# A change to a kernel

A Trainium2 kernel in raw Bass. Each change is traced through the code before it is run; then its result is given, and at the end why.

## The inputs

From the reference program:

~~~python
kernel_name = 'mk_vit_tower_d1_tok_img768_r4_a4e7ed'
~~~

The reference program's inputs, by name, type and shape:

~~~text
x: float32 [16, 3, 64, 64]
L0_tok_W0: float32 [64, 48]
L0_tok_b0: float32 [64]
L0_tok_W1: float32 [64, 192]
L0_tok_b1: float32 [64]
L0_tok_W2: float32 [64, 768]
L0_tok_b2: float32 [64]
L0_tok_Wf: float32 [192, 192]
L0_tok_bf: float32 [192]
L0_tok_idx0: int32 [4096]
L0_tok_idx1: int32 [1024]
L0_tok_idx2: int32 [256]
L0_attn_w_qkv: float32 [192, 576]
L0_attn_w_out: float32 [192, 192]
L0_attn_b_out: float32 [192]
L0_attn_ln_g: float32 [192]
L0_attn_ln_b: float32 [192]
L0_ffn_Wr: float32 [16, 192]
L0_ffn_W1: float32 [16, 192, 768]
L0_ffn_b1: float32 [16, 768]
L0_ffn_W2: float32 [16, 768, 192]
L0_ffn_b2: float32 [16, 192]
~~~

## The kernel

This version passes the check below. Parts that the changes do not touch are left out, as marked.

~~~python
import concourse.bass as bass
from concourse import mybir
from contextlib import ExitStack
def vit_tower(nc, x0, x1, x2, w0t, w1t, w2t, b012, wft, bf, idx0, idx1, idx2, w_qkv, w_out, b_out, ln_g, ln_b,
              wrt, ew1, eb1, ew2, eb2, c_ident, c_tri, c_interp1, c_interp2, c_iota, out):
    fp32, bf16, i32 = mybir.dt.float32, mybir.dt.bfloat16, mybir.dt.int32
    ALU, ACT, AX = mybir.AluOpType, mybir.ActivationFunctionType, mybir.AxisListType
    ds = bass.ds
    P = 128
    B, T, E = out.shape
    TT = T // P
    NT = B * TT
    GP = 16
    C0, C1, C2 = (a.shape[1] // B for a in (x0, x1, x2))
    T1, T2 = idx1.shape[0] // GP, idx2.shape[0] // GP
    EM = w0t.shape[1]
    KH = E // 2
    HD, HEADS = 16, E // 16
    U, HU = 4, HEADS // 4
    HH = HEADS // 2
    NPART = 3
# ... lines 22 to 28 stand in the diff
    PAIRS = TOPK * NT
    NTILE = PAIRS + NE - 1
    CG = 8
    EPS = 1e-5
    SCALE = 1.0 / HD ** 0.5
# ... lines 34 to 39 stand in the diff
    ctx = ExitStack()
    with ctx:
        def sb(name, shape, dt=fp32):
            return ctx.enter_context(nc.sbuf_tensor(name, shape, dt))
        def ps(name, shape):
# ... lines 45 to 48 left out
        ident16 = sb("ident16", [P, P], bf16)
        tri = sb("tri", [P, P])
        tri16 = sb("tri16", [P, P], bf16)
        ones16 = sb("ones16", [P, P], bf16)
# ... lines 53 to 68 stand in the diff
        bout_b = sb("bout_b", [P, E])
        lng_b = sb("lng_b", [P, E])
        lnb_b = sb("lnb_b", [P, E])
        i0 = sb("i0", [P, TT, GP], i32)
        i1 = sb("i1", [P, T1 * GP // P], i32)
        i2 = sb("i2", [P, T2 * GP // P], i32)
        n_shared, n_pixels = 17800, 5840
        shared = sb("shared", [P, n_shared])
        pixels = sb("pixels", [P, n_pixels])
        def carve(memory, size):
            at = [0]
            def part(shape, dt=fp32):
                n = 1
                for d in shape[1:]:
                    n *= d
                if dt == bf16:
                    n //= 2
                a = memory[0:shape[0], at[0]:at[0] + n]
                at[0] += n
                assert at[0] <= size
                if dt != fp32:
                    a = a.bitcast(dt)
                names = "abcd"[:len(shape) - 1]
                if len(shape) == 2:
                    return a
                return a.rearrange(f"p ({' '.join(names)}) -> p {' '.join(names)}",
                                   **dict(zip(names[1:], shape[2:])))
            return part
        early_pixels = carve(pixels, n_pixels)
        g2 = early_pixels([P, T2 * GP // P, B * C2])
# ... lines 99 to 110 stand in the diff
        rs1 = sb("rs1", [P, TT])
        var1 = sb("var1", [P, TT])
        xn1 = sb("xn1", [P, TT, E])
        x1T = sb("x1T", [KH, 2, T])
        early = carve(shared, n_shared)
        qk = early([KH, 2, NPART, 2, T], bf16)
        qkr = [early([KH, 2 * T]) for which in range(2)]
        qs = [early([KM, HEADS, T], bf16) for p in range(2)]
        ks = [early([KM, HEADS, T], bf16) for p in range(2)]
        v = [sb(f"v{p}", [P, TT, HEADS, 2 * HD]) for p in range(2)]
        negmax = sb("negmax", [P, TT, HEADS])
        nmr = sb("nmr", [P, 2, TT, HH])
# ... lines 123 to 128 stand in the diff
        onT = sb("onT", [KH, 2 * T])
        yb = sb("yb", [P, TT, E])
        st2 = sb("st2", [P, TT, 6])
        mv2 = sb("mv2", [P, TT, 2])
        rs2 = sb("rs2", [P, TT])
        var2 = sb("var2", [P, TT])
        yn = sb("yn", [P, TT, E])
        yg = sb("yg", [P, TT, E])
        yl = sb("yl", [P, TT, E])
# ... lines 138 to 141 left out
        xrow = sb("xrow", [P, NT, E])
        x2T = sb("x2T", [KH, 2 * T])
        lg = sb("lg", [P, NT, NE])
        x2c = sb("x2c", [P, TT, E])
        padrow = sb("padrow", [P, E])
        tokid_i = sb("tokid_i", [P, NT], i32)
        padid_i = sb("padid_i", [P, NTILE], i32)
        late = carve(shared, n_shared)
        onehot = carve(pixels, n_pixels)
# ... lines 151 to 185 left out
        w2b = [late([P, FC, E]) for p in range(2)]
        b2b = [late([P, E]) for p in range(2)]
        NB = 4
        xt = [late([P, E]) for b in range(NB)]
# ... lines 190 to 195 left out
        ysum = [late([P, E]) for b in range(NB)]
        CT, NC = 4, NT // 4
        pair1 = carve(shared, n_shared)([P, NT, E])
        BK = ps("BK", [P, 8, 512])
        S, ST, M0, M1 = BK[:, 0:HU, :], BK[:, HU:2 * HU, :], BK[:, 6, :], BK[:, 7, :]
# ... lines 201 to 219 stand in the diff
            step(-1, 1, True, True, False, False, False)
            step(0, 0, True, True, True, False, False)
            step(1, 1, True, True, True, True, False)
            step(2, 0, True, True, True, True, True)
            with eng.Fori(1, B // 2 - 2) as k:
                step(2 * k + 1, 1, True, True, True, True, True)
                step(2 * k + 2, 0, True, True, True, True, True)
            step(B - 3, (B - 3) % 2, True, True, True, True, True)
            step(B - 2, (B - 2) % 2, False, True, True, True, True)
            step(B - 1, (B - 1) % 2, False, False, True, True, True)
            step(B, B % 2, False, False, False, True, True)
            step(B + 1, (B + 1) % 2, False, False, False, False, True)
        def apart(eng):
            eng.wait_ge(s["ld_const"], n_const)
        def more(n):
            return not isinstance(n, int) or n + 1 < B
        def half(i, p):
            return (i - p) // 2
        def wait_prev(eng, which, count):
            if not (isinstance(count, int) and count <= 0):
                eng.wait_ge(which, count)
        def tile_at(k, n):
            return k + n // 4, n % 4
        def moe_loads(sp):
            sp.wait_ge(s["r_tab"], 1)
            def expert(t):
                return sp.value_load(tab[0:1, ds(t, 1)], min_val=0, max_val=NE - 1)
            def fresh(t):
                if isinstance(t, int) and t < 2:
                    return None
                return sp.value_load(r_new[0:1, ds(t, 1)], min_val=0, max_val=1)
            def first(t, p):
                e, new = expert(t), fresh(t)
                wait_prev(sp, s["m_s1"], t - 1)
                sp.dma_start(w1b[p][0:KH, :, :], ew1[ds(e, 1), :, :].rearrange("a (c p) f -> p (a c) f", p=KH),
                             cond=new) \
                    .then_inc(s[f"m_wa{p}"], 16)
                sp.dma_start(w1b[p][KH:KH + 1, 1, :], eb1[ds(e, 1), :], cond=new).then_inc(s[f"m_wa{p}"], 16)
            def second(t, p):
                e, new = expert(t), fresh(t)
                wait_prev(sp, s["m_s2"], t - 1)
                sp.dma_start(w2b[p][:, :, :], ew2[ds(e, 1), :, :].rearrange("a (c p) d -> p (a c) d", p=P),
# ... lines 262 to 264 left out
                sp.dma_start(b2b[p][:, :], eb2[ds(e, 1), :].rearrange("a d -> (a d)").partition_broadcast(P),
# ... lines 266 to 278 left out
            for c in range(NC):
                at = slice(c * CT, (c + 1) * CT)
# ... lines 281 to 288 left out
        def moe_tensor(pe):
            pe.wait_ge(s["r_cnt"], 1)
            f = r_cnt[:, :, :].rearrange("p t e -> p (t e)")
            nc.tensor.matmul(M0, tri16[:, :], f, start=True, stop=True).then_inc(s["pe_rank"], 1)
            nc.tensor.matmul(M1, ones16[:, :], f, start=True, stop=True).then_inc(s["pe_tot"], 1)
# ... lines 294 to 356 left out
        def moe_vector(dve):
# ... lines 358 to 367 left out
            dve.wait_ge(s["dve_lg"], B)
# ... lines 369 to 384 left out
            V.tensor_tensor(r_cnt[:, :, :], r_hot[0][:, :, :], r_hot[1][:, :, :], ALU.add).then_inc(s["r_cnt"], 1)
# ... lines 386 to 420 left out
            for c in range(PAIRS // CG):
                b, at = c % 2, slice(c * CG, (c + 1) * CG)
# ... lines 423 to 453 left out
            def biased(q, r):
# ... lines 455 to 458 left out
                V.tensor_tensor(ysum[r][:, :], Y[p], b2b[p][:, :], ALU.add).then_inc(s["m_y"], 1)
# ... lines 460 to 470 left out
            for c in range(NC):
                dve.wait_ge(s[f"ld_p{c}"], 32)
                for k, rows in ((0, xrow), (1, pair1)):
                    for t in range(c * CT, (c + 1) * CT):
                        last = V.scalar_tensor_tensor(hr[:, t, :], rows[:, t, :], r_gate[k][:, t:t + 1], hr[:, t, :],
                                                      ALU.mult, ALU.add)
# ... lines 477 to 479 left out
        def moe_gpsimd(pool):
            tok = r_id[:, :, :].rearrange("p k t -> p (k t)")
            for c in range(PAIRS // CG):
# ... lines 483 to 485 left out
                nc.gpsimd.tensor_tensor(oh_v[c % 2][:, :, :], oh_hi[c % 2][:, :, :],
                                        tok[:, c * CG:(c + 1) * CG].unsqueeze(2).to_broadcast([P, CG, NTILE]),
                                        ALU.mult).then_inc(s["oh_id"], 1)
            pool.wait_ge(s["r_meta"], 2)
            pool.wait_ge(s["ld_pad"], 16)
            pool.wait_ge(s["st_x2"], 16)
            def rows(t):
# ... lines 493 to 501 left out
            for t in range(NB):
                rows(t)
            for t in range(NTILE):
                if t + NB < NTILE:
                    rows(t + NB)
                place(t)
        @block.sync
        def _(sp):
            sp.dma_start(i0[:, :, :], idx0.rearrange("(c p g) -> p c g", c=TT, g=GP)).then_inc(s["ld_idx0"], 16)
            sp.dma_start(i2[:, :], idx2.rearrange("(p c) -> p c", p=P)).then_inc(s["ld_idx2"], 16)
# ... lines 512 to 521 stand in the diff
                (bout_b[:, :], b_out.partition_broadcast(P)), (lng_b[:, :], ln_g.partition_broadcast(P)),
                (lnb_b[:, :], ln_b.partition_broadcast(P)),
# ... lines 524 to 532 stand in the diff
                sp.wait_ge(s["act_nmT"], 2 * i + v + 1)
                sp.dma_start(qs[p][KS:KM, v * HH:(v + 1) * HH, :], nmT[:, v, :]).then_inc(s[f"ld_mx{v}"], 16)
            def st_qk(n, p, which):
                apart(sp)
                sp.wait_ge(s["pool_k3" if which else "pool_q3"], n + 1)
                sp.dma_start(qk_d[p, which].rearrange("b (c r) t -> r b c t", r=KH), qk[:, which, :, :, :]) \
                    .then_inc(s[f"st_qk{p}"], 16)
            def ld_qk(p, m, which):
                sp.wait_ge(s[f"st_qk{p}"], 32 * m + 16 * which + 16)
                src = qk_d[p, which]
                if which:
                    for at, part in enumerate(KPART):
                        sp.dma_start(ks[p][at * HD:(at + 1) * HD, :, :],
                                     src[part].rearrange("(d h) t -> d h t", d=HD)).then_inc(s[f"ld_qk{p}"], 16)
                    return
                at = 0
                for nq in range(NPART, 0, -1):
# ... lines 550 to 559 stand in the diff
                    a_mx(i, p, 0)
                if tb:
                    m = half(n, q)
                    st_qk(n, q, 0)
                    ld_qk(q, m, 0)
                    st_qk(n, q, 1)
                if att:
# ... lines 567 to 576 stand in the diff
            sp.dma_start(g1_d.rearrange("(p c) n -> p c n", p=P), g1r[:, :, :]).then_inc(s["st_g1"], 16)
# ... lines 578 to 584 stand in the diff
            moe_loads(sp)
# ... lines 586 to 627 stand in the diff
                for c in range(2):
                    for t in range(TT):
                        last = transpose(M0[0:KH, (c * TT + t) * P:(c * TT + t + 1) * P],
                                         xn1[:, t, c * KH:(c + 1) * KH], P)
                last.then_inc(s["pe_x1T"], 1)
            def f_qk(n, which, free, done):
                pe.wait_ge(free, n + 1)
                for h in range(2):
                    at = which * E + h * KH
                    for c in range(2):
                        last = nc.tensor.matmul(M0[0:KH, h * T:(h + 1) * T], wqkv[:, c, at:at + KH], x1T[:, c, :],
                                                start=(c == 0), stop=(c == 1))
                last.then_inc(done, 1)
            def f_v(n):
                pe.wait_ge(s["dve_k"], n + 1)
                for t in range(TT):
                    for c in range(2):
                        last = nc.tensor.matmul(M0[:, t * E:(t + 1) * E], x1T[:, c, t * P:(t + 1) * P],
                                                wqkv[:, c, 2 * E:3 * E], start=(c == 0), stop=(c == 1))
                last.then_inc(s["pe_v"], 1)
            def a_s(i, p, u):
                if u == 0:
                    pe.wait_ge(s[f"ld_qk{p}"], N_QK * half(i, p) + N_QK)
                wait_prev(pe, s["dve_max"], U * i + u)
                for t in range(TT):
                    for a in range(HU):
                        h = HU * u + a
                        last = nc.tensor.matmul(S[:, a, t * T:(t + 1) * T], qs[p][0:KS, h, t * P:(t + 1) * P],
                                                ks[p][0:KS, h, :], start=True, stop=True)
                last.then_inc(s["pe_s"], 1)
            def a_nmT(i, v):
# ... lines 659 to 663 left out
                last.then_inc(s["pe_nmT"], 1)
            def a_st(i, p, u):
                if u % 2 == 0:
                    pe.wait_ge(s[f"ld_mx{u // 2}"], 16 * (i + 1))
                wait_prev(pe, s["act_exp"], U * i + u)
                for t in range(TT):
                    for a in range(HU):
                        h = HU * u + a
                        last = nc.tensor.matmul(ST[:, a, t * T:(t + 1) * T], ks[p][:, h, t * P:(t + 1) * P],
                                                qs[p][:, h, :], start=True, stop=True)
                last.then_inc(s["pe_st"], 1)
            def a_pv(i, p, u):
                if u == 0:
                    pe.wait_ge(s["act_v"], i + 1)
                pe.wait_ge(s["act_exp"], U * i + u + 1)
                for t in range(TT):
                    for a in range(HU):
                        last = nc.tensor.matmul(M1[32 * a:32 * a + 32, 0:T], v[p][:, t, HU * u + a, :],
                                                pT[u % 2][:, a, t * T:(t + 1) * T],
                                                start=(t == 0), stop=(t == TT - 1))
                last.then_inc(s["pe_pv"], 1)
            def b_oT(j, t):
                if t == 0:
                    pe.wait_ge(s["act_oT"], U * j + U)
# ... lines 688 to 691 left out
                last.then_inc(s["pe_oT"], 1)
            def b_onT(j):
# ... lines 694 to 699 left out
                last.then_inc(s["pe_onT"], 1)
            def b_y(j):
                pe.wait_ge(s["act_onT"], j + 1)
                for t in range(TT):
                    for c in range(2):
                        last = nc.tensor.matmul(M1[:, t * E:(t + 1) * E],
                                                onT[:, (c * TT + t) * P:(c * TT + t + 1) * P], wo[:, c, :],
                                                start=(c == 0), stop=(c == 1))
                last.then_inc(s["pe_yat"], 1)
            def b_x2T(j):
# ... lines 710 to 714 left out
                last.then_inc(s["pe_x2T"], 1)
            def b_lg(j):
# ... lines 717 to 722 left out
                last.then_inc(s["pe_lg"], 1)
            def step(i, p, ta, tb, att, clo, fin):
                n2, n, j, j2 = i + 2, i + 1, i - 1, i - 2
                if att:
                    a_s(i, p, 0)
                if clo:
                    pe.wait_ge(s["act_oT"], U * j + 3)
# ... lines 730 to 734 left out
                if att:
# ... lines 736 to 738 left out
                if tb:
                    f_qk(n, 0, s["act_x1T"], s["pe_q"])
                if att:
# ... lines 742 to 745 left out
                if tb:
                    f_qk(n, 1, s["dve_q"], s["pe_k"])
                if att:
                    a_s(i, p, 3)
                if clo:
                    if att:
                        pe.wait_ge(s["act_nmT"], 2 * i + 1)
                    b_onT(j)
                if att:
                    a_st(i, p, 0)
# ... lines 756 to 762 stand in the diff
                if att:
                    pe.wait_ge(s["dve_yb"], j + 1) if clo else pe.wait_ge(s["act_nmT"], 2 * i + 1)
                    a_nmT(i, 1)
                    a_st(i, p, 1)
                if ta:
# ... lines 768 to 784 stand in the diff
                    elif clo:
                        pe.wait_ge(s["dve_yb"], j + 1)
                    b_x2T(j2)
                if att:
                    a_st(i, p, 2)
                if ta:
                    f_h(n2)
                if fin:
                    b_lg(j2)
                if att:
# ... lines 795 to 821 stand in the diff
                nc.scalar.activation(x1T[:, :, :].rearrange("p c t -> p (c t)"), M0[0:KH, :], ACT.Copy) \
                    .then_inc(s["act_x1T"], 1)
            def f_qk(n, p, which, scale, ready, done):
                act.wait_ge(ready, n + 1)
                if which == 0:
                    wait_prev(act, s[f"st_qk{1 - p}"], 32 * half(n + 1, 1 - p))
                nc.scalar.activation(qk[:, which, 0, :, :].rearrange("p h t -> p (h t)"), M0[0:KH, :], ACT.Copy,
                                     scale=scale).then_inc(done, 1)
            def f_qk2(n, which, ready, done):
                act.wait_ge(ready, n + 1)
                nc.scalar.activation(qk[:, which, 1, :, :].rearrange("p h t -> p (h t)"), qkr[which][:, :], ACT.Copy) \
                    .then_inc(done, 1)
            def f_v(n, p):
                act.wait_ge(s["pe_v"], n + 1)
                wait_prev(act, s["pe_pv"], U * (n - 1))
                nc.scalar.activation(v[p][:, :, :, 0:HD],
                                     M0[:, 0:TT * E].rearrange("p (t h d) -> p t h d", t=TT, d=HD), ACT.Copy) \
                    .then_inc(s["act_v"], 1)
            def a_nmT(i, v):
                act.wait_ge(s["pe_nmT"], 2 * i + v + 1)
                nc.scalar.activation(nmT[:, v, :], M1[0:NPART * HH, 0:T], ACT.Copy).then_inc(s["act_nmT"], 1)
            def a_exp(i, u):
                act.wait_ge(s["pe_st"], U * i + u + 1)
                wait_prev(act, s["pe_pv"], U * i + u - 1)
                nc.scalar.activation(pT[u % 2][:, :, :], ST[:, :, :], ACT.Exp).then_inc(s["act_exp"], 1)
            def a_oT(i, u):
                act.wait_ge(s["pe_pv"], U * i + u + 1)
                if u == 0:
                    wait_prev(act, s["pe_oT"], TT * i)
                nc.scalar.activation(oT[:, u, :], M1[0:HU * 32, 0:T], ACT.Copy).then_inc(s["act_oT"], 1)
            def b_onT(j):
                act.wait_ge(s["pe_onT"], j + 1)
                wait_prev(act, s["pe_yat"], j)
                nc.scalar.activation(onT[:, :], M1[0:KH, :], ACT.Copy).then_inc(s["act_onT"], 1)
            def b_x2T(j):
                act.wait_ge(s["pe_x2T"], j + 1)
                wait_prev(act, s["pe_lg"], j)
                nc.scalar.activation(x2T[:, :], M1[0:KH, :], ACT.Copy).then_inc(s["act_x2T"], 1)
            def step(i, p, ta, tb, att, clo, fin):
                n2, n, j, j2 = i + 2, i + 1, i - 1, i - 2
                if clo:
                    a_oT(j, 3)
                if tb:
                    f_x1T(n)
                    f_qk(n, 1 - p, 0, SCALE, s["pe_q"], s["act_q"])
                if att:
                    a_nmT(i, 0)
                if tb:
                    f_qk2(n, 0, s["dve_q"], s["act_q2"])
                    f_qk(n, 1 - p, 1, 1.0, s["pe_k"], s["act_k"])
# ... lines 872 to 875 left out
                if att:
# ... lines 877 to 879 left out
                if att:
                    a_nmT(i, 1)
                    a_exp(i, 1)
                if ta:
# ... lines 884 to 918 stand in the diff
                last.then_inc(done_st, 1)
                apart(dve)
                dve.wait_ge(done_st, n + 1)
                for t in range(TT):
                    last = nc.vector.bn_aggr(mv[:, t, :], st[:, t, :])
                last.then_inc(done_mv, 1)
            def normalize(dst, src, mv, rs):
                for t in range(TT):
                    last = nc.vector.tensor_scalar(dst(t), src(t), mv[:, t, 0:1], rs[:, t:t + 1],
                                                   ALU.subtract, ALU.mult)
                return last
# ... lines 930 to 936 stand in the diff
                dve.wait_ge(s["dve_h"], n + 1)
                wait_prev(dve, s["pool_rs1"], n)
                norm_stats(lambda t: hr[:, ds(TT * n + t, 1), :].rearrange("p a e -> p (a e)"),
                           st1, mv1, s["dve_st1"], s["dve_mv1"], n)
            def f_x1(n):
                dve.wait_ge(s["pool_rs1"], n + 1)
                wait_prev(dve, s["pe_x1T"], n)
                normalize(lambda t: xn1[:, t, :], lambda t: hr[:, ds(TT * n + t, 1), :].rearrange("p a e -> p (a e)"),
                          mv1, rs1).then_inc(s["dve_x1"], 1)
            def f_qk(n, which, scale, ready, done):
                dve.wait_ge(ready, n + 1)
                nc.vector.scalar_tensor_tensor(qkr[which][:, :], M0[0:KH, :], scale,
                                               qk[:, which, 0, :, :].rearrange("p h t -> p (h t)"),
                                               ALU.mult, ALU.subtract).then_inc(done, 1)
            def a_max(i, u):
                dve.wait_ge(s["pe_s"], U * i + u + 1)
# ... lines 953 to 957 left out
            def b_on(j, t):
                dve.wait_ge(s["pe_oT"], TT * j + t + 1)
                if t == 0:
                    wait_prev(dve, s["pe_onT"], j)
# ... lines 962 to 964 left out
                nc.vector.tensor_tensor(on[:, t, :, :], m[:, :, 0:HD],
                                        rden[:, t, :].unsqueeze(2).to_broadcast([P, HEADS, HD]), ALU.mult) \
                    .then_inc(s["dve_on"], 1)
            def b_yb(j):
                dve.wait_ge(s["pe_yat"], j + 1)
                nc.vector.tensor_tensor(yb[:, :, :], M1[:, 0:TT * E].rearrange("p (t e) -> p t e", e=E),
                                        bout_b[:, :].unsqueeze(1).to_broadcast([P, TT, E]), ALU.add) \
# ... lines 972 to 976 left out
            def b_yn(j):
                dve.wait_ge(s["pool_rs2"], j + 1)
                wait_prev(dve, s["pool_h2"], j)
                normalize(lambda t: yn[:, t, :], lambda t: yb[:, t, :], mv2, rs2).then_inc(s["dve_yn"], 1)
            def b_stats(j):
                apart(dve)
                dve.wait_ge(s["pool_h2"], j + 1)
                wait_prev(dve, s["pool_rs3"], j)
                norm_stats(lambda t: hr[:, ds(TT * j + t, 1), :].rearrange("p a e -> p (a e)"),
                           st3, mv3, s["dve_st3"], s["dve_mv3"], j)
            def b_x2(j):
                dve.wait_ge(s["pool_rs3"], j + 1)
                wait_prev(dve, s["pool_r"], j)
                wait_prev(dve, s["pe_x2T"], j)
                normalize(lambda t: x2c[:, t, :], lambda t: hr[:, ds(TT * j + t, 1), :].rearrange("p a e -> p (a e)"),
                          mv3, rs3).then_inc(s["dve_x2"], 1)
            def b_lg(j):
                dve.wait_ge(s["pe_lg"], j + 1)
                nc.vector.tensor_copy(lg[:, ds(TT * j, TT), :], M1[:, 0:TT * NE].rearrange("p (t e) -> p t e", e=NE)) \
                    .then_inc(s["dve_lg"], 1)
            def step(i, p, ta, tb, att, clo, fin):
                n2, n, j, j2 = i + 2, i + 1, i - 1, i - 2
# ... lines 999 to 1006 left out
                if tb:
                    f_qk(n, 0, SCALE, s["act_q"], s["dve_q"])
                if att:
                    a_max(i, 2)
                if tb:
                    f_qk(n, 1, 1.0, s["act_k"], s["dve_k"])
                if att:
# ... lines 1014 to 1022 left out
                if ta:
                    f_h(n2)
                if fin:
                    b_lg(j2)
                if ta:
                    f_hst(n2)
                if clo:
                    b_stats(j)
                if ta:
                    f_x1(n2)
# ... lines 1033 to 1035 left out
        def _(pool):
            nc.gpsimd.memset(mhalf[:, :], -0.5)
            nc.gpsimd.memset(epsc[:, :], EPS)
            nc.gpsimd.memset(padrow[:, :], 0.0).then_inc(s["pool_init"], 1)
            pool.wait_ge(s["pool_init"], 1)
            nc.gpsimd.iota(padid_i[:, :], [[P, NTILE]], base=FIRST + NTOK + 1, channel_multiplier=1) \
                .then_inc(s["pool_init"], 1)
            nc.gpsimd.iota(tokid_i[:, :], [[1, NT]], base=1, channel_multiplier=NT).then_inc(s["pool_init"], 1)
            pool.wait_ge(s["ld_idx2"], 16)
            for c in range(T2 * GP // P):
                nc.gpsimd.indirect_dma_start(g2[:, c, :], None, x2,
                                             bass.IndirectOffsetOnAxis(i2[:, c:c + 1], 0)).then_inc(s["ga2"], 16)
            pool.wait_ge(s["ld_idx1"], 16)
            for c in range(T1 * GP // P):
                nc.gpsimd.indirect_dma_start(g1r[:, c, :], None, x1,
                                             bass.IndirectOffsetOnAxis(i1[:, c:c + 1], 0)).then_inc(s["ga1"], 16)
            pool.wait_ge(s["ld_idx0"], 16)
            for c in range(TT):
                for g in range(GP):
                    nc.gpsimd.indirect_dma_start(g0[:, c, g, :], None, x0,
                                                 bass.IndirectOffsetOnAxis(i0[:, c, g:g + 1], 0)) \
                        .then_inc(s["ga0"], 16)
            pool.wait_ge(s["ga0"], 16 * TT * GP)
            pool.wait_ge(s["ld_g1"], 16)
# ... lines 1060 to 1066 stand in the diff
            def rsqrt(rs, mv, var, ready, free, added, done, n):
                pool.wait_ge(ready, n + 1)
                wait_prev(pool, free, n)
                nc.gpsimd.tensor_tensor(var[:, :], mv[:, :, 1], epsc[:, :], ALU.add).then_inc(added, 1)
# ... lines 1071 to 1077 left out
            def a_nm(i, v):
                pool.wait_ge(s["dve_max"], U * i + 2 * v + 2)
                wait_prev(pool, s["pe_nmT"], 2 * i)
                m, rest, at = negmax[:, :, v * HH:(v + 1) * HH], nmr[:, v, :, :], NPART * (2 * i + v)
                one = ones[:, 0:TT * HH].rearrange("p (t h) -> p t h", t=TT)
                nc.gpsimd.tensor_tensor(nm[:, v, :, 0, :], m, one, ALU.mult).then_inc(s["pool_nmp"], 1)
                pool.wait_ge(s["pool_nmp"], at + 1)
                nc.gpsimd.tensor_tensor(rest, m, nm[:, v, :, 0, :], ALU.subtract).then_inc(s["pool_nmp"], 1)
                pool.wait_ge(s["pool_nmp"], at + 2)
                nc.gpsimd.tensor_tensor(nm[:, v, :, 1, :], rest, one, ALU.mult).then_inc(s["pool_nmp"], 1)
                pool.wait_ge(s["pool_nmp"], at + 3)
                nc.gpsimd.tensor_tensor(nm[:, v, :, 2, :], rest, nm[:, v, :, 1, :], ALU.subtract) \
                    .then_inc(s["pool_nm"], 1)
            def step(i, p, ta, tb, att, clo, fin):
                n2, n, j, j2 = i + 2, i + 1, i - 1, i - 2
                if att:
# ... lines 1094 to 1096 left out
                if att:
# ... lines 1098 to 1100 left out
                if clo:
                    hj = hr[:, ds(TT * j, TT), :]
                    rsqrt(rs2, mv2, var2, s["dve_mv2"], s["dve_yn"], s["pool_var2"], s["pool_rs2"], j)
                    pool.wait_ge(s["dve_yn"], j + 1)
                    nc.gpsimd.tensor_tensor(yg[:, :, :], yn[:, :, :], lng_b[:, :].unsqueeze(1).to_broadcast([P, TT, E]),
                                            ALU.mult).then_inc(s["pool_ln"], 1)
                    pool.wait_ge(s["pool_ln"], 2 * j + 1)
                    nc.gpsimd.tensor_tensor(yl[:, :, :], yg[:, :, :], lnb_b[:, :].unsqueeze(1).to_broadcast([P, TT, E]),
                                            ALU.add).then_inc(s["pool_ln"], 1)
                    pool.wait_ge(s["pool_ln"], 2 * j + 2)
                    nc.gpsimd.tensor_tensor(hj, hj, yl[:, :, :], ALU.add).then_inc(s["pool_h2"], 1)
                    apart(pool)
                    pool.wait_ge(s["pool_h2"], j + 1)
                if fin:
                    hj2 = hr[:, ds(TT * j2, TT), :]
                    pool.wait_ge(s["dve_x2"], j2 + 1)
                    nc.gpsimd.tensor_copy(xrow[:, ds(TT * j2, TT), :], x2c[:, :, :])
                    nc.gpsimd.tensor_tensor(hj2, hj2, x2c[:, :, :], ALU.add).then_inc(s["pool_r"], 1)
                if ta:
                    rsqrt(rs1, mv1, var1, s["dve_mv1"], s["dve_x1"], s["pool_var1"], s["pool_rs1"], n2)
# ... lines 1121 to 1138 left out
def kernel(**inputs):
# ... lines 1140 to 1145 left out
    B, C, H, _ = x.shape
    T, P = 256, 128
# ... lines 1148 to 1176 left out
~~~

## The check

Each version is built for the chip and then run in the instruction-level simulator with its race detector on. The run must end, and the outputs must be finite and agree with the reference within bounds. A version can fail by a data race, a semaphore race, a deadlock, NaN or inf, wrong values, a read of memory that it has not written, or a refusal by the build. The simulator fills memory that was never written with NaN and refuses most reads of bytes that still belong to an earlier tile. The race detector takes semaphore waits and drains, with what follows from them, as order. Queue order serves between TensorE's matmuls and transposes, except in the row-tile case below; on another engine it does not order a compute instruction's write after an earlier compute instruction's read, whatever the distance. It also counts as data races, when nothing orders them, two engines on one PSUM bank and 32-partition quadrant, reads included; two matmuls from different row tiles of one tiling mode into one bank and quadrant; and two Pool instructions in which different Q7 cores both read or both write the same 16 partitions, the cores being counted from each operand's start partition. A wait on an engine's compute instruction covers its earlier compute instructions. Most reads of SBUF or PSUM bytes last written under another tensor's name are refused, padding included.

## Change 1, to the kernel above

~~~diff
--- before.py
+++ after.py
@@ -22,7 +22,10 @@
     QPART, KPART = (0, 1, 2, 0, 1, 0), (0, 0, 0, 1, 1, 2)
     KS = len(QPART) * HD
     KM = KS + NPART
-    NX1, NX2 = GP * C1 // KH, GP * C2 // KH
+    X0, X1, X2 = GP * C0, GP * C1, GP * C2
+    NX1, NX2 = X1 // KH, X2 // P
+    G1, B2 = GP // NX1, P // T2
+    assert X0 + T2 + T1 == P
     NE, _, FF = ew1.shape
     FC = FF // P
     TOPK = 2
@@ -34,6 +37,7 @@
     x2_d = nc.dram_tensor("x2_rows", ((NT + 1) * P, E), fp32).ap()
     g1_d = nc.dram_tensor("level1_patches", (idx1.shape[0], x1.shape[1]), fp32).ap()
     g2_d = nc.dram_tensor("level2_patches", (idx2.shape[0], x2.shape[1]), fp32).ap()
+    o2_d = nc.dram_tensor("level2_rows", (B * T2, E), fp32).ap()
     qk_d = nc.dram_tensor("qk_parts", (2, 2, NPART, E, T), bf16).ap()
     NTOK, FIRST = NT * P, NT * P + P
     pair_d = nc.dram_tensor("pair_rows", (FIRST + NTOK + NTILE * P, E), fp32).ap()
@@ -53,16 +57,18 @@
         ones = sb("ones", [P, P])
         mhalf = sb("mhalf", [P, TT])
         epsc = sb("epsc", [P, TT])
-        bd = sb("bd", [P, P])
-        rr = sb("rr", [P, T])
-        bd2 = sb("bd2", [P, EM])
-        rr2 = sb("rr2", [P, T])
+        w0s = sb("w0s", [X0, EM])
         w1s = sb("w1s", [KH, NX1, EM])
-        w2s = sb("w2s", [KH, NX2, EM])
-        bias01 = sb("bias01", [P, 1])
-        bias2 = sb("bias2", [EM, 1])
-        wfa = sb("wfa", [P, E])
-        wfb = sb("wfb", [EM + 1, E])
+        w2s = sb("w2s", [P, NX2, EM])
+        wf = sb("wf", [EM, 3, E])
+        bcol = sb("bcol", [EM, 3])
+        brep = sb("brep", [EM, 3, P])
+        bf_b = sb("bf_b", [P, E])
+        wT = sb("wT", [EM, X2 + X1 + X0])
+        w1f = sb("w1f", [KH, NX1, E])
+        w0f = sb("w0f", [X0, E])
+        hbias = sb("hbias", [P, E])
+        hl = sb("hl", [P, T])
         wqkv = sb("wqkv", [KH, 2, 3 * E])
         wo = sb("wo", [KH, 2, E])
         wr = sb("wr", [KH, 2, NE])
@@ -99,12 +105,8 @@
         g1r = early_pixels([P, T1 * GP // P, B * C1])
         g0 = early_pixels([P, TT, GP, B * C0])
         g1 = carve(pixels, n_pixels)([T1, GP, B * C1])
+        hrow = carve(pixels, n_pixels)([P, B, E])
         xs0 = sb("xs0", [P, TT, GP, C0])
-        xs1 = sb("xs1", [T1, GP, C1])
-        xs2 = [sb(f"xs2{p}", [T2, GP, C2]) for p in range(2)]
-        x12T = sb("x12T", [KH, NX1 * T1 + NX2 * T2])
-        y01 = sb("y01", [P, T])
-        y2 = sb("y2", [EM + 1, T])
         hr = sb("hr", [P, NT, E])
         st1 = sb("st1", [P, TT, 6])
         mv1 = sb("mv1", [P, TT, 2])
@@ -123,6 +125,14 @@
         nm = sb("nm", [P, 2, TT, NPART, HH], bf16)
         nmT = sb("nmT", [NPART * HH, 2, T], bf16)
         pT = [early([P, HU, 2 * T]) for p in range(2)]
+        x2r = early([P, B // B2, X2])
+        x2Ts = early([P, B // B2, NX2, P])
+        o2s = early([P, B // B2, E])
+        under_qs = carve(shared, n_shared)
+        under_qs([P, 5 * 2 * T])
+        g1t = under_qs([T1, B, X1])
+        x1Ts = under_qs([KH, B, NX1, T1])
+        w2f = sb("w2f", [P, NX2, E])
         oT = sb("oT", [HU * 32, U, T])
         rden = sb("rden", [P, TT, HEADS])
         on = sb("on", [P, TT, HEADS, HD])
@@ -201,19 +211,19 @@
         H = [BK[:, 2 * p:2 * p + 2, :].rearrange("p b n -> p (b n)")[:, 0:FF] for p in range(2)]
         XT = [BK[:, 4 + p, :] for p in range(2)]
         Y = [BK[:, 6 + p, 0:E] for p in range(2)]
-        names = ("ld_const ld_idx0 ld_idx1 ld_idx2 ga0 ga1 ga2 ld_w dve_init pool_init ld_pad pool_xs "
-                 "pe_xT pe_o12 pe_y pe_h pe_x1T pe_q pe_k pe_v pe_s pe_nmT pe_st pe_pv "
-                 "pe_oT pe_onT pe_yat pe_x2T pe_lg act_xT act_o12 act_y act_x1T act_q act_k act_nmT act_exp "
+        names = ("ld_const ld_idx0 ld_idx1 ld_idx2 ga0 ga1 ga2 dve_init pool_init ld_pad pool_xs "
+                 "pe_xT pe_h pe_x1T pe_q pe_k pe_v pe_s pe_nmT pe_st pe_pv "
+                 "pe_oT pe_onT pe_yat pe_x2T pe_lg act_xT act_x1T act_q act_k act_nmT act_exp "
                  "act_oT act_onT act_x2T dve_max pool_nmp pool_nm dve_on dve_rden dve_h dve_st1 dve_mv1 dve_x1 dve_q dve_k pool_q3 pool_k3 act_q2 act_k2 act_v "
                  "dve_yb dve_st2 dve_mv2 dve_yn dve_st3 dve_mv3 dve_x2 dve_lg pool_rs1 pool_rs2 pool_rs3 "
-                 "ld_xs20 ld_xs21 st_g2 st_g1 ld_g1 st_qk0 st_qk1 ld_qk0 ld_qk1 ld_mx0 ld_mx1 pool_var1 pool_var2 pool_var3 pool_ln pool_h2 pool_r "
+                 "pe_wT act_wT pe_wf act_wf dve_wf dve_g1 dve_b pe_x2T_ act_x2T_ pe_o2 act_o2 st_o2 ld_x2 ld_o2 pe_x1T_ act_x1T_ pe_o1 act_o1 st_g2 st_g1 ld_g1 st_qk0 st_qk1 ld_qk0 ld_qk1 ld_mx0 ld_mx1 pool_var1 pool_var2 pool_var3 pool_ln pool_h2 pool_r "
                  "r_dve r_ls r_exp r_cnt pe_rank pe_tot r_id r_tab r_meta oh_hi oh_lo oh_id oh_pe st_x2 "
                  "m_x0 m_x1 m_x2 m_x3 m_wa0 m_wa1 m_wb0 m_wb1 m_b0 m_b1 m_tr m_xT m_s1 m_gelu m_s2 m_y "
                  "m_sc0 m_sc1 m_sc2 m_sc3 ld_p0 ld_p1 ld_p2 ld_p3 ld_p4 ld_p5 ld_p6 ld_p7 c_first c_out "
                  "out_done").split()
         s = {n: sem(n) for n in names}
         N_QK = 16 * (NPART + len(KPART))
-        n_const = 16 * 16
+        n_const = 16 * 19
         block = ctx.enter_context(nc.Block())
         def over_images(eng, step):
             step(-2, 0, True, False, False, False, False)
@@ -512,10 +522,13 @@
             sp.dma_start(i1[:, :], idx1.rearrange("(p c) -> p c", p=P)).then_inc(s["ld_idx1"], 16)
             consts = [
                 (ident[:, :], c_ident), (tri[:, :], c_tri), (iota[:, :], c_iota),
+                (w0s[:, :], w0t),
                 (w1s[:, :, :], w1t.rearrange("(c p) e -> p c e", p=KH)),
-                (w2s[:, :, :], w2t.rearrange("(c p) e -> p c e", p=KH)),
-                (bias01[:, :], b012[0:P, :]), (bias2[:, :], b012[P:P + EM, :]),
-                (wfa[:, :], wft[0:P, :]), (wfb[0:EM, :], wft[P:E, :]), (wfb[EM:EM + 1, :], bf),
+                (w2s[:, :, :], w2t.rearrange("(c p) e -> p c e", p=P)),
+                *((bcol[:, l:l + 1], b012[l * EM:(l + 1) * EM, :]) for l in range(3)),
+                (wf[:, :, :], wft.rearrange("(l e) n -> e l n", l=3)),
+                (bf_b[:, :], bf.rearrange("a n -> (a n)").partition_broadcast(P)),
+                (hl[X0:X0 + T2, :], c_interp2), (hl[X0 + T2:P, :], c_interp1),
                 (wqkv[:, :, :], w_qkv.rearrange("(c p) n -> p c n", p=KH)),
                 (wo[:, :, :], w_out.rearrange("(c p) n -> p c n", p=KH)),
                 (wr[:, :, :], wrt.rearrange("(c p) n -> p c n", p=KH)),
@@ -524,9 +537,6 @@
             ]
             for dst, src in consts:
                 sp.dma_start(dst, src).then_inc(s["ld_const"], 16)
-            sp.wait_ge(s["dve_init"], 1)
-            for dst, src in ((bd[0:GP * C0, 0:EM], w0t), (rr[P - T1:P, :], c_interp1), (rr2[0:T2, :], c_interp2)):
-                sp.dma_start(dst, src).then_inc(s["ld_w"], 16)
             sp.wait_ge(s["pool_init"], 3)
             sp.dma_start(x2_d[NT * P:NT * P + P, :], padrow[:, :]).then_inc(s["ld_pad"], 16)
             def a_mx(i, p, v):
@@ -550,10 +560,6 @@
                     sp.dma_start(qs[p][at * HD:(at + nq) * HD, :, :],
                                  src[0:nq].rearrange("b (d h) t -> b d h t", d=HD)).then_inc(s[f"ld_qk{p}"], 16)
                     at += nq
-            def f_xs2(n, p):
-                wait_prev(sp, s["pe_xT"], n - 1)
-                sp.dma_start(xs2[p][:, :, :], g2_d.rearrange("(t g) (b c) -> b t g c", g=GP, c=C2)[ds(n, 1)]
-                             .rearrange("a t g c -> (a t) g c")).then_inc(s[f"ld_xs2{p}"], 16)
             def step(i, p, ta, tb, att, clo, fin):
                 n, q = i + 1, 1 - p
                 if att:
@@ -567,10 +573,6 @@
                     a_mx(i, p, 1)
                 if tb:
                     ld_qk(q, m, 1)
-                if att:
-                    sp.wait_ge(s["pe_st"], U * i + U)
-                if ta and more(i + 2):
-                    f_xs2(i + 3, q)
             sp.wait_ge(s["ga2"], 16 * (T2 * GP // P))
             sp.dma_start(g2_d.rearrange("(p c) n -> p c n", p=P), g2[:, :, :]).then_inc(s["st_g2"], 16)
             sp.wait_ge(s["ga1"], 16 * (T1 * GP // P))
@@ -578,7 +580,16 @@
             sp.wait_ge(s["st_g2"], 16)
             sp.wait_ge(s["st_g1"], 16)
             sp.dma_start(g1[:, :, :], g1_d.rearrange("(t g) n -> t g n", g=GP)).then_inc(s["ld_g1"], 16)
-            f_xs2(0, 0)
+            rows = g2_d.rearrange("(t g) (b c) -> b t g c", g=GP, c=C2)
+            for b in range(B):
+                at = b % B2 * T2
+                sp.dma_start(x2r[at:at + T2, b // B2, :].rearrange("t (g c) -> t g c", c=C2), rows[b]) \
+                    .then_inc(s["ld_x2"], 16)
+            sp.wait_ge(s["act_o2"], 1)
+            sp.dma_start(o2_d.rearrange("(k q) e -> q k e", q=P), o2s[:, :, :]).then_inc(s["st_o2"], 16)
+            sp.wait_ge(s["st_o2"], 16)
+            sp.wait_ge(s["dve_g1"], 1)
+            sp.dma_start(hrow[X0:X0 + T2, :, :], o2_d.rearrange("(b t) e -> t b e", t=T2)).then_inc(s["ld_o2"], 16)
             over_images(sp, step)
             sp.wait_ge(s["pool_r"], B)
             sp.dma_start(x2_d[0:NT * P, :].rearrange("(p t) e -> p t e", t=NT), xrow[:, :, :]).then_inc(s["st_x2"], 16)
@@ -586,42 +597,71 @@
         @block.tensor
         def _(pe):
             pe.wait_ge(s["ld_const"], n_const)
-            pe.wait_ge(s["ld_w"], 48)
             pe.wait_ge(s["dve_init"], 3)
             def transpose(dst, src, n):
                 return nc.tensor.matmul(dst, src, ident[0:n, 0:n], start=True, stop=True, is_transpose=True)
-            def f_xT(n, p):
+            def fold():
+                flat = BK[:, 0:2, :].rearrange("p b n -> p (b n)")
+                for c in range(NX2):
+                    transpose(flat[0:EM, c * P:(c + 1) * P], w2s[:, c, :], P)
+                for c in range(NX1):
+                    transpose(flat[0:EM, X2 + c * KH:X2 + (c + 1) * KH], w1s[:, c, :], KH)
+                transpose(flat[0:EM, X2 + X1:X2 + X1 + X0], w0s[:, :], X0).then_inc(s["pe_wT"], 1)
+                pe.wait_ge(s["act_wT"], 1)
+                for c in range(NX2):
+                    nc.tensor.matmul(BK[:, 2 + c // 2, c % 2 * E:(c % 2 + 1) * E], wT[:, c * P:(c + 1) * P], wf[:, 2, :],
+                                     start=True, stop=True)
+                for c in range(NX1):
+                    at = X2 + c * KH
+                    nc.tensor.matmul(BK[0:KH, 5, c * E:(c + 1) * E], wT[:, at:at + KH], wf[:, 1, :], start=True, stop=True)
+                nc.tensor.matmul(BK[0:X0, 6, 0:E], wT[:, X2 + X1:X2 + X1 + X0], wf[:, 0, :], start=True, stop=True)
+                pe.wait_ge(s["dve_b"], 1)
+                for l in range(3):
+                    last = nc.tensor.matmul(BK[:, 6, E:2 * E], brep[:, l, :], wf[:, l, :], start=(l == 0), stop=(l == 2))
+                last.then_inc(s["pe_wf"], 1)
+            def level2():
+                pe.wait_ge(s["ld_x2"], 16 * B)
+                pe.wait_ge(s["act_wf"], 1)
+                for k in range(B // B2):
+                    for c in range(NX2):
+                        at = k * NX2 + c
+                        last = transpose(BK[:, at // 4, at % 4 * P:(at % 4 + 1) * P], x2r[:, k, c * P:(c + 1) * P], P)
+                last.then_inc(s["pe_x2T_"], 1)
+                pe.wait_ge(s["act_x2T_"], 1)
+                pe.wait_ge(s["dve_wf"], 1)
+                for k in range(B // B2):
+                    for c in range(NX2):
+                        last = nc.tensor.matmul(BK[:, 7, k * E:(k + 1) * E], x2Ts[:, k, c, :], w2f[:, c, :],
+                                                start=(c == 0), stop=(c == NX2 - 1))
+                last.then_inc(s["pe_o2"], 1)
+            def level1():
+                pe.wait_ge(s["dve_g1"], 1)
+                for b in range(B):
+                    for c in range(NX1):
+                        at = b * NX1 + c
+                        last = transpose(BK[0:KH, at // 8, at % 8 * T1:(at % 8 + 1) * T1],
+                                         g1t[:, b, c * KH:(c + 1) * KH], T1)
+                last.then_inc(s["pe_x1T_"], 1)
+                pe.wait_ge(s["act_x1T_"], 1)
+                pe.wait_ge(s["act_o2"], 1)
+                for b in range(B):
+                    for c in range(NX1):
+                        last = nc.tensor.matmul(BK[P - T1:P, b // 2, b % 2 * E:(b % 2 + 1) * E], x1Ts[:, b, c, :],
+                                                w1f[:, c, :], start=(c == 0), stop=(c == NX1 - 1))
+                    if b % 2:
+                        last.then_inc(s["pe_o1"], 1)
+                pe.wait_ge(s["act_o1"], B // 2)
+                pe.wait_ge(s["dve_wf"], 2)
+                pe.wait_ge(s["ld_o2"], 16)
+            def f_xT(n):
                 for c in range(TT):
-                    transpose(M0[0:GP * C0, c * P:(c + 1) * P], xs0[:, c, :, :].rearrange("p g c -> p (g c)"), P)
-                f = xs1[:, :, :].rearrange("p g c -> p (g c)")
-                for c in range(NX1):
-                    transpose(M0[0:KH, T + c * T1:T + (c + 1) * T1], f[:, c * KH:(c + 1) * KH], T1)
-                f = xs2[p][:, :, :].rearrange("p g c -> p (g c)")
-                at = T + NX1 * T1
-                for c in range(NX2):
-                    last = transpose(M0[0:KH, at + c * T2:at + (c + 1) * T2], f[:, c * KH:(c + 1) * KH], T2)
+                    last = transpose(M0[0:X0, c * P:(c + 1) * P], xs0[:, c, :, :].rearrange("p g c -> p (g c)"), P)
                 last.then_inc(s["pe_xT"], 1)
-            def f_o12(n):
+            def f_h(n):
                 pe.wait_ge(s["act_xT"], n + 1)
-                for c in range(NX1):
-                    nc.tensor.matmul(M0[P - T1:P, 0:EM], x12T[:, c * T1:(c + 1) * T1], w1s[:, c, :],
-                                     start=(c == 0), stop=(c == NX1 - 1))
-                at = NX1 * T1
-                for c in range(NX2):
-                    last = nc.tensor.matmul(M0[0:T2, EM:2 * EM], x12T[:, at + c * T2:at + (c + 1) * T2],
-                                            w2s[:, c, :], start=(c == 0), stop=(c == NX2 - 1))
-                last.then_inc(s["pe_o12"], 1)
-            def f_y(n):
-                pe.wait_ge(s["act_o12"], n + 1)
-                nc.tensor.matmul(M0[:, 0:T], bd[:, :], rr[:, :], start=True, stop=True)
-                nc.tensor.matmul(M0[0:EM, T:2 * T], bd2[:, :], rr2[:, :], start=True, stop=True) \
-                    .then_inc(s["pe_y"], 1)
-            def f_h(n):
-                pe.wait_ge(s["act_y"], n + 1)
                 for c in range(TT):
-                    o = M0[:, c * E:(c + 1) * E]
-                    nc.tensor.matmul(o, y01[:, c * P:(c + 1) * P], wfa[:, :], start=True, stop=False)
-                    last = nc.tensor.matmul(o, y2[:, c * P:(c + 1) * P], wfb[:, :], start=False, stop=True)
+                    last = nc.tensor.matmul(M0[:, c * E:(c + 1) * E], hl[:, c * P:(c + 1) * P],
+                                            hrow[:, ds(n, 1), :].rearrange("p a e -> p (a e)"), start=True, stop=True)
                 last.then_inc(s["pe_h"], 1)
             def f_x1T(n):
                 pe.wait_ge(s["dve_x1"], n + 1)
@@ -756,7 +796,6 @@
                 if clo:
                     b_y(j)
                 if ta:
-                    pe.wait_ge(s[f"ld_xs2{p}"], 16 * half(n2, p) + 16)
                     pe.wait_ge(s["pool_xs"], n2 + 1)
                 if tb:
                     f_v(n)
@@ -768,17 +807,13 @@
                     if tb:
                         apart(pe)
                         pe.wait_ge(s["act_v"], n + 1)
-                    f_xT(n2, p)
+                    f_xT(n2)
                 if att:
                     pe.wait_ge(s["act_nmT"], 2 * i + 2)
                     a_pv(i, p, 0)
-                if ta:
-                    f_o12(n2)
                 if att:
                     pe.wait_ge(s["act_oT"], U * i + 1)
                     a_pv(i, p, 1)
-                if ta:
-                    f_y(n2)
                 if fin:
                     if att:
                         pe.wait_ge(s["act_oT"], U * i + 2)
@@ -795,27 +830,41 @@
                     a_st(i, p, 3)
                     pe.wait_ge(s["dve_lg"], j2 + 1) if fin else pe.wait_ge(s["act_oT"], U * i + 2)
                     a_pv(i, p, 2)
+            fold()
+            level2()
+            level1()
             over_images(pe, step)
             moe_tensor(pe)
         @block.scalar
         def _(act):
             act.wait_ge(s["ld_const"], n_const)
+            def copies():
+                act.wait_ge(s["pe_wT"], 1)
+                nc.scalar.activation(wT[:, :], BK[0:EM, 0:2, :].rearrange("p b n -> p (b n)")[:, 0:X2 + X1 + X0],
+                                     ACT.Copy).then_inc(s["act_wT"], 1)
+                act.wait_ge(s["pe_wf"], 1)
+                nc.scalar.activation(w2f[:, :, :].rearrange("p (b c) e -> p b c e", c=2),
+                                     BK[:, 2:5, 0:2 * E].rearrange("p b (c e) -> p b c e", e=E), ACT.Copy)
+                nc.scalar.activation(w1f[:, :, :], BK[0:KH, 5, 0:2 * E].rearrange("p (c e) -> p c e", e=E), ACT.Copy) \
+                    .then_inc(s["act_wf"], 1)
+                act.wait_ge(s["pe_x2T_"], 1)
+                nc.scalar.activation(x2Ts[:, :, :, :].rearrange("p k c t -> p (k c t)"),
+                                     BK[:, 0:3, :].rearrange("p b n -> p (b n)"), ACT.Copy).then_inc(s["act_x2T_"], 1)
+                act.wait_ge(s["pe_o2"], 1)
+                nc.scalar.activation(o2s[:, :, :], BK[:, 7, 0:2 * E].rearrange("p (k e) -> p k e", e=E), ACT.Copy) \
+                    .then_inc(s["act_o2"], 1)
+                act.wait_ge(s["pe_x1T_"], 1)
+                nc.scalar.activation(x1Ts[:, :, :, :].rearrange("p b c t -> p (b c t)"),
+                                     BK[0:KH, 0:4, :].rearrange("p b n -> p (b n)"), ACT.Copy).then_inc(s["act_x1T_"], 1)
+                for b in range(B // 2):
+                    act.wait_ge(s["pe_o1"], b + 1)
+                    nc.scalar.activation(hrow[P - T1:P, 2 * b:2 * b + 2, :],
+                                         BK[P - T1:P, b, 0:2 * E].rearrange("p (k e) -> p k e", e=E), ACT.Copy) \
+                        .then_inc(s["act_o1"], 1)
             def f_xT(n):
                 act.wait_ge(s["pe_xT"], n + 1)
-                wait_prev(act, s["pe_y"], n)
-                nc.scalar.activation(rr[0:GP * C0, :], M0[0:GP * C0, 0:T], ACT.Copy)
-                nc.scalar.activation(x12T[:, :], M0[0:KH, T:2 * T], ACT.Copy).then_inc(s["act_xT"], 1)
-            def f_o12(n):
-                act.wait_ge(s["pe_o12"], n + 1)
-                nc.scalar.activation(bd[P - T1:P, EM:2 * EM], M0[P - T1:P, 0:EM], ACT.Copy)
-                nc.scalar.activation(bd2[0:T2, :], M0[0:T2, EM:2 * EM], ACT.Copy) \
-                    .then_inc(s["act_o12"], 1)
-            def f_y(n):
-                act.wait_ge(s["pe_y"], n + 1)
                 wait_prev(act, s["pe_h"], n)
-                nc.scalar.activation(y01[:, :], M0[:, 0:T], ACT.Identity, bias=bias01[:, :])
-                nc.scalar.activation(y2[0:EM, :], M0[0:EM, T:2 * T], ACT.Identity, bias=bias2[:, :]) \
-                    .then_inc(s["act_y"], 1)
+                nc.scalar.activation(hl[0:X0, :], M0[0:X0, 0:T], ACT.Copy).then_inc(s["act_xT"], 1)
             def f_x1T(n):
                 act.wait_ge(s["pe_x1T"], n + 1)
                 wait_prev(act, s["pe_v"], n)
@@ -884,35 +933,41 @@
                     f_xT(n2)
                 if att:
                     a_oT(i, 0)
-                if ta:
-                    f_o12(n2)
                 if att:
                     a_oT(i, 1)
-                if ta:
-                    f_y(n2)
                 if fin:
                     b_x2T(j2)
                 if att:
                     a_exp(i, 2)
                     a_exp(i, 3)
                     a_oT(i, 2)
+            copies()
             over_images(act, step)
             moe_scalar(act)
         @block.vector
         def _(dve):
-            for a in (bd, rr, bd2):
-                nc.vector.memset(a[:, :], 0.0)
-            nc.vector.memset(rr2[:, :], 0.0).then_inc(s["dve_init"], 1)
+            nc.vector.memset(ones[:, :], 1.0).then_inc(s["dve_init"], 1)
             for p in range(2):
                 nc.vector.memset(v[p][:, :, :, :], 1.0)
                 nc.vector.memset(ks[p][KS:KM, :, :], 1.0)
-            nc.vector.memset(ones[:, :], 1.0)
-            nc.vector.memset(y2[EM:EM + 1, :], 1.0).then_inc(s["dve_init"], 1)
+            nc.vector.memset(ones16[:, :], 1.0).then_inc(s["dve_init"], 1)
             dve.wait_ge(s["dve_init"], 2)
             dve.wait_ge(s["ld_const"], n_const)
-            nc.vector.memset(ones16[:, :], 1.0)
+            for l in range(3):
+                last = nc.vector.tensor_scalar(brep[:, l, :], ones[0:EM, :], bcol[:, l:l + 1], None, ALU.mult)
+            last.then_inc(s["dve_b"], 1)
             nc.vector.tensor_copy(tri16[:, :], tri[:, :])
             nc.vector.tensor_copy(ident16[:, :], ident[:, :]).then_inc(s["dve_init"], 1)
+            dve.wait_ge(s["pe_wf"], 1)
+            nc.vector.tensor_tensor(hbias[:, :], BK[:, 6, E:2 * E], bf_b[:, :], ALU.add)
+            nc.vector.tensor_copy(w0f[:, :], BK[0:X0, 6, 0:E]).then_inc(s["dve_wf"], 1)
+            dve.wait_ge(s["ld_g1"], 16)
+            nc.vector.tensor_copy(g1t[:, :, :].rearrange("t b (g c) -> t b g c", c=C1),
+                                  g1[:, :, :].rearrange("t g (b c) -> t b g c", c=C1)).then_inc(s["dve_g1"], 1)
+            dve.wait_ge(s["dve_wf"], 1)
+            dve.wait_ge(s["dve_g1"], 1)
+            nc.vector.tensor_copy(hrow[0:X0, :, :], w0f[:, :].unsqueeze(1).to_broadcast([X0, B, E])) \
+                .then_inc(s["dve_wf"], 1)
             def norm_stats(src, st, mv, done_st, done_mv, n):
                 for t in range(TT):
                     last = nc.vector.bn_stats(st[:, t, :], src(t))
@@ -930,7 +985,8 @@
             def f_h(n):
                 dve.wait_ge(s["pe_h"], n + 1)
                 dst = hr[:, ds(TT * n, TT), :]
-                nc.vector.tensor_copy(dst, M0[:, 0:TT * E].rearrange("p (t e) -> p t e", e=E)) \
+                nc.vector.tensor_tensor(dst, M0[:, 0:TT * E].rearrange("p (t e) -> p t e", e=E),
+                                        hbias[:, :].unsqueeze(1).to_broadcast([P, TT, E]), ALU.add) \
                     .then_inc(s["dve_h"], 1)
             def f_hst(n):
                 apart(dve)
@@ -1060,7 +1116,6 @@
             pool.wait_ge(s["dve_init"], 3)
             def f_xs(n):
                 wait_prev(pool, s["pe_xT"], n)
-                nc.gpsimd.tensor_copy(xs1[:, :, :], g1[:, :, ds(n * C1, C1)])
                 nc.gpsimd.tensor_copy(xs0[:, :, :, :].rearrange("p t g c -> p (t g) c"),
                                       g0[:, :, :, ds(n * C0, C0)].rearrange("p t g c -> p (t g) c")) \
                     .then_inc(s["pool_xs"], 1)
~~~

### Trace

**1. Hunks.**
- Constants: X0, X1, X2; NX2 now divides by P; G1, B2; an assert.
- DRAM `o2_d`.
- SBUF: `bd, rr, bd2, rr2, bias01, bias2, wfa, wfb` out; `w0s, wf, bcol, brep, bf_b, wT, w1f, w0f, hbias, hl` in. `xs1, xs2, x12T, y01, y2` out, `hrow` carved from `pixels`.
- `x2r, x2Ts, o2s` after `pT` in `shared`; `g1t, x1Ts` at word 2560; `w2f` separate.
- Semaphores: old names out, more new ones in; `n_const` is 16*19.
- SP: new constant loads, `f_xs2` and the `pe_st` wait out; x2r, o2_d, hrow DMAs in.
- PE: `fold`, `level2`, `level1`; shorter `f_xT`, `f_h`; `f_o12`, `f_y` out.
- ACT: `copies`; DVE: brep, hbias, w0f, g1t, hrow, `f_h` add; Pool: xs1 copy out.

**2. Sizes.** S, ST and M0 at bank 6 give HU=3, so HEADS=12, E=192, KH=96, EM=64. T=256; the old x12T filled T columns: T1=64, T2=16, with C0=3, C1=12, C2=48. X0=48, X1=192, X2=768, NX1=2, NX2=6. 48+16+64=128, so the assert holds. B2=8; x2Ts is copied from three banks (1536 words = B/8 * 6 * 128), so B=16.

**3. Constant count.** ident, tri, iota, w0s, w1s, w2s make 6; bcol 9; wf 10; bf_b 11; two hl 13; wqkv, wo, wr 16; bout_b, lng_b, lnb_b 19. It matches `16 * 19`.

**4. Carved space.** In `shared`: qk 1536, qkr 1024 (2560), qs 3072 (5632), ks 3072 (8704), pT 3072 (11776), x2r 1536 (13312), x2Ts 1536 (14848), o2s 384 (15232), under 17800. `under_qs` skips 5*2*256=2560: g1t is 2560..5632, exactly qs; x1Ts 2048 words is 5632..7680, over ks. Does x1Ts destroy the ones in `ks[p][KS:KM]`? KS=96, and x1Ts occupies partitions 0..95, so rows 96..98 survive. In `pixels`, hrow is 0..3072, over g2, g1r, g1; g0 sits at 3072..4608, untouched. Names stay `shared` and `pixels`. Separate tensors grow by about 689 words a partition (2.7 KB); parts of the total are left out, so it cannot be formed.

**5. fold.** Transposes land at columns 0..768, 768..960, 960..1008 of banks 0-1; bank 1 starts at 512, and no block crosses it (384..512, 512..640; last 960..1008). ACT copies 1008 columns after `pe_wT`, all written. Products go to banks 2-4 (w2f), 5 (w1f), 6 columns 0..192 (w0f). The bias sum uses bank 6 columns 192..384, with `start=(l == 0)`. Does that clearing harm w0f? The Trainium skill's PSUM page says bits are cleared, not data, and w0f's single matmul is done. brep needs `ones` and bcol: DVE waits `dve_init` 2 and `ld_const`; PE waits `dve_b`. All row tiles start at row 0. After `pe_wf`, ACT reads banks 2-5 while DVE reads bank 6: disjoint.

**6. level2.** `ld_x2` reaches 16*16=256, the total. b=0 fills rows 0..15 of k=0; b=7 rows 112..127; b=15 rows 112..127 of k=1. Feature order (g c) agrees with w2t split by 128. Twelve transposes fill banks 0..2; ACT's earlier reads end with `act_wT` and `act_wf`, both waited. Matmuls use bank 7, two groups one after the other. o2s row k*128+q is b*16+t, as `"(b t) e -> t b e"` reads back. SP waits `st_o2` before that read.

**7. level1.** Last trip b=15, c=1: at=31, bank 3, columns 448..512; every column of the four banks is written. Banks 0-2 are free by `act_x2T_`, bank 3 by `act_wf`. The outputs then go to partitions 64..127 of banks 0..7: bank 7 freed by `act_o2`, bank 6 by `dve_wf` 1, 4-5 by `act_wf`, 0-3 by `act_x1T_`. ACT reads bank b after `pe_o1` b+1 while PE writes later banks; disjoint. PE waits `act_o1` 8 before M0, M1, S, ST are reused.

**8. hrow over gathered data.** Who may still read the old bytes? st_g2 and st_g1 finish before SP issues the g1 load, and DVE waits `ld_g1`. DVE then waits `dve_g1` before writing rows 0..47; SP waits it before rows 48..63; ACT's rows 64..127 follow PE's `dve_g1` through `pe_o1`. PE's `act_o1`, `dve_wf` 2 and `ld_o2` waits cover all three writers.

**9. Deadlock.** SP holds back over_images for `act_o2` and `dve_g1`. act_o2 needs PE level2, which needs ld_x2 (already issued), act_wf and dve_wf 1. dve_g1 needs pe_wf and ld_g1, already issued; the gathers need only index loads and pool_init. No cycle.

**10. The removed wait.** `sp.wait_ge(s["pe_st"], U * i + U)` could have protected qs[p], ks[p]: step i+1 loads them for image i+2 while PE may still run a_st(i). With real numbers, i=1: step 2 loads qs[1] for image 3. First comes `a_mx(2,0,0)`, waiting act_nmT 5; ACT makes that after pe_nmT of image 2, issued on PE after `a_st(1, p, 3)`. The TensorE page says matmuls complete in program order, so the reads are over. At step -1 no attention precedes; PE's reads of g1t and x1Ts come before the pe_q that image 0's q and k need. What feeds `pool_q3` is left out, but the printed `act_nmT` wait covers every trip with earlier readers.

**11. Image loop.** hl[0:48] is rewritten after `wait_prev(act, s["pe_h"], n)`; for n=0 nothing read it. PE f_h waits act_xT n+1, so bank 6 is free of ACT and hl is ready. Last trip: step(B-3) has n2=15, inside hrow. DVE's f_h takes one PSUM and one SBUF input; hbias was covered by the `dve_wf` 1 wait. The next M0 write, f_x1T, waits dve_x1, after f_h. M1 waits on act_oT and act_nmT are printed unchanged. xs0 reuse still waits pe_xT.

**12. Values.** hl rows 0..47 patches, 48..63 interp2, 64..127 interp1, against hrow w0f, o2, o1: the same linear map reassociated in fp32. Per-level biases pass through wf into hbias, plus bf once. The old ones row and bias columns are fully replaced.

**13. g1t copy operand.** Source and target have partition plus [16,16,12], legal for a copy; qs is not yet in use.

**14. Weighing.** No fault remains. The riskiest access is reloading qs/ks without the pe_st wait, closed by `sp.wait_ge(s["act_nmT"], 2 * i + v + 1)`; next is hrow over g1, closed by `dve_g1`. Remaining doubt lies in total SBUF space and unseen lines. The forecast is a pass.

Verdict before the run: it passes the check (chance of passing: 83 in 100).

### Result

The version passed the check.

## Why change 1 passed

A near version deadlocked:

~~~text
DeadlockException: Deadlock detected!
simulate(): machine quiescent with 19 timeline(s) still parked — deadlock:
  core 0 I-100: parked on SemWait { wait: SyncWait { sync_type: semaphore, id: 172, ant_name: Some("act_o2"), wait_mode: sem_ge_imm, wait_value: Some(1), wait_reg: None }, receive_overhead_ns: 0 }
  core 0 I-2737: parked on SemWait { wait: SyncWait { sync_type: semaphore, id: 100, ant_name: Some("ld_const"), wait_mode: sem_ge_imm, wait_value: Some(336), wait_reg: None }, receive_overhead_ns: 4 }
[cut]
~~~

From that version to this one:

~~~diff
--- before.py
+++ after.py
@@ -224,5 +224,5 @@
         s = {n: sem(n) for n in names}
         N_QK = 16 * (NPART + len(KPART))
-        n_const = 16 * 21
+        n_const = 16 * 19
         block = ctx.enter_context(nc.Block())
         def over_images(eng, step):
@@ -622,4 +622,5 @@
             def level2():
                 pe.wait_ge(s["ld_x2"], 16 * B)
+                pe.wait_ge(s["act_wf"], 1)
                 for k in range(B // B2):
                     for c in range(NX2):
@@ -628,5 +629,4 @@
                 last.then_inc(s["pe_x2T_"], 1)
                 pe.wait_ge(s["act_x2T_"], 1)
-                pe.wait_ge(s["act_wf"], 1)
                 pe.wait_ge(s["dve_wf"], 1)
                 for k in range(B // B2):
~~~

The easiest place to break is the constant count. `for dst, src in consts` issues one DMA per entry, each ending in `.then_inc(s["ld_const"], 16)`. The list has 19 entries, the three `bcol` columns and two `hl` loads included, so the semaphore stops at 304, and `n_const = 16 * 19` waits for exactly that.

The near version had `n_const = 16 * 21`. Its message shows I-2737 parked on `ld_const` with wait value 336, which no increment can reach. ACT and PE wait for `n_const` before their setup, and DVE before it fills `brep`, so `copies` never produces `act_o2`. I-100, likely SP's `sp.wait_ge(s["act_o2"], 1)`, parks behind it. The rule comes from code and message: a wait above the sum of all increments never ends.

The second difference is a PSUM matter the deadlock hid. `level2` transposes into banks 0 to 2, while `copies` reads `BK[:, 2:5, 0:2 * E]` into `w2f`. With `pe.wait_ge(s["act_wf"], 1)` placed after the transposes, PE could write bank 2 during that read, likely a bank conflict (not run). The PSUM page of the Trainium skill calls such a pair a collision. The early wait orders them.

On a chip. No chip run of this version is shown, and a pass in the simulator leaves that open.

The trace in hindsight. The forecast was right. Step 3 decided it: 6, 9, 10, 11, 13, 16 and 19 entries recount correctly against `16 * 19`. Step 6 closed the other repaired place, twelve transposes over banks 0 to 2 with `act_wT` and `act_wf` both waited. The 15232 words of step 4, its growth of 689 words and the wait value 5 of step 10 recount the same. Step 14 ranked the `qs`/`ks` reload as riskiest, whereas the near version failed on the constant count, which step 3 had closed. Step 4 left the SBUF total open because lines are left out, and step 10 did not see what feeds `pool_q3`; the pass settles both for the check.

To carry over. When a change adds or drops loads that share one completion semaphore, count the list entries, unpacked generators included, and compare 16 times that number with the waited constant. When setup reuses PSUM banks, check that the wait on the earlier reader stands before the first write into its bank, not merely before a later use.
